# A change to a kernel

A Trainium2 kernel in raw Bass. Each change is traced through the code before it is run; then its result is given, and at the end why.

## The inputs

The reference program's inputs, by name, type and shape:

~~~text
x: float32 [32, 32, 512]
cond_128: float32 [32, 128]
fside_S_0: float32 [32]
L0_cond_weight: float32 [32, 8, 9]
L0_cond_c_weight: float32 [32, 128]
L0_ffn_w_gate: float32 [8, 170, 64]
L0_ffn_w_up: float32 [8, 170, 64]
L0_ffn_w_down: float32 [8, 64, 170]
L1_cond_W0: float32 [128, 128]
L1_cond_b0: float32 [128]
L1_cond_W1: float32 [128, 128]
L1_cond_b1: float32 [128]
L1_cond_W2: float32 [128, 8]
L1_cond_b2: float32 [8]
L1_cond_weight: float32 [8, 32, 32, 1]
L1_cond_bias_k: float32 [8, 32]
L1_ffn_gate_w: float32 [32, 512]
L1_ffn_expert_w: float32 [32, 512, 512]
L1_ffn_expert_b: float32 [32, 512]
~~~

## The kernel

This version passes the check below. Parts that the changes do not touch are left out, as marked.

~~~python
import concourse.bass as bass
from concourse import mybir
from contextlib import ExitStack
F32 = mybir.dt.float32
F32R = mybir.dt.float32r
BF16 = mybir.dt.bfloat16
I32 = mybir.dt.int32
U32 = mybir.dt.uint32
ALU = mybir.AluOpType
ACT = mybir.ActivationFunctionType
AX = mybir.AxisListType
P = 128
NB, CH, D = 32, 32, 512
TOK = NB * CH
NT = TOK // P
NPT = P // CH
R = D // P
TAPS = 9
QW = P + 2
OCT = 8
IN8, HID8, OUT8 = D // OCT, 170, D // OCT
OB = P // OCT
HC = -(-HID8 // OB)
HALF = TOK // 2
TPH = NT // 2
BW = HC * IN8
KC = 8
E = 32
DC = D // P
U = 8
NW = 2 * U
EARLY, MIDDLE = 3, 12
LAG = 5
XU = 2
G0 = E // U - 1
CHUNKS = TOK // P
XMAX = 16
PADROW = 1 << 20
C_ID, C_IO, C_MK, C_TRI, C_THR, C_ONE = 0, 128, 160, 164, 196, 204
CF_W = C_ONE + P
B_UP, B_ONE = 0, P
CB_W = 2 * P
GROUPS = {
    "nets": (("cond", NB), ("cwt", CH), ("w0", P), ("w1", P), ("w2", KC), ("b01", 2), ("rows", CH + KC)),
    "mix": (("perm", OCT * P // 2), ("wrep", CH * KC), ("bkr", KC)),
    "kept": (("cbf", CB_W // 2), ("gwt", DC * E), ("rec", NT * 2 * 4)),
}
NETS, MIX, KEPT = (sum(w for _, w in GROUPS[g]) for g in ("nets", "mix", "kept"))
def split(ap, group):
    out, at = [], 0
    for _, w in GROUPS[group]:
        out.append(ap[:, at:at + w])
        at += w
    return out
def build_adaln_ffn(nc, a):
    ctx = ExitStack()
    with ctx:
        def dram(name, shape, dt):
            return nc.dram_tensor(name, shape, dt, kind="Internal").ap()
# ... lines 60 to 63 left out
        def region(size):
            at = cur[0]
            cur[0] += -(-size // 32) * 32
            assert cur[0] <= nc.sbuf_usable_end, (cur[0], nc.sbuf_usable_end)
            return at
        def put(name, shape, dt, at):
            return nc.alloc_sbuf_tensor_at(name, shape, dt, offset=at)
        def own(name, shape, dt):
            n = 4 if dt != BF16 else 2
            for s in shape[1:]:
                n *= s
            return put(name, shape, dt, region(n))
        class Cursor:
            def __init__(self, at, size):
                self.at, self.end = at, at + size
            def put(self, name, shape, dt):
                n = 4 if dt != BF16 else 2
                for s in shape[1:]:
                    n *= s
                t = put(name, shape, dt, self.at)
                self.at += -(-n // 32) * 32
                assert self.at <= self.end, name
                return t
        MB = R * HC * P * 4
        YB = R * TOK * 4
# ... lines 89 to 106 left out
        su = Cursor(r_h, 2 * HC * HALF * 4)
        xp = su.put("xp", [P, NB, QW], F32)
        base = su.put("base", [P, 3, BW], F32)
        wc = su.put("wc", [P, 3, P], F32)
        nets = su.put("nets", [P, NETS], F32)
        cb = su.put("cb", [P, NB, CH], F32)
# ... lines 113 to 121 left out
        perm, wrep, bkr = split(mix[:], "mix")
        perm = perm.bitcast(BF16).rearrange("p (k o) -> p k o", k=OCT)
        wrep = wrep.rearrange("p (o k) -> p o k", k=KC)
        prod = sw.put("prod", [P, CH, KC], F32)
# ... lines 126 to 164 left out
        before = own("before", [E, XMAX], F32)
        lst = own("lst", [1, 2 * XMAX + 1 + XMAX], F32)
        todo = own("todo", [1, 2 * XMAX + 1], I32)
        bank = [ctx.enter_context(nc.psum_tensor(f"bank{i}", [P, 512], F32)) for i in range(8)]
        CONV = bank[0:2]
        CBB = bank[2:4]
        PG, PU = bank[2:4], bank[5:7]
        PD = (bank[4], bank[7])
        G, UU, DN = bank[0:2], bank[2:4], bank[5:7]
        BY, BT = bank[4], bank[7]
        XT, RS = bank[0:2], bank[2:4]
        def LG(j):
            return DN[0] if j == TPH - 1 else G[0]
        def PS(j):
            return DN[0] if j in (TPH - 2, TPH - 1) else UU[0]
        def sem(name):
            return ctx.enter_context(nc.semaphore(name))
        wc_in, cf_in, nets_in, mix_in, sel_in, kept_in, eb_in, base_in = (
            sem(s) for s in ("wc_in", "cf_in", "nets_in", "mix_in", "sel_in", "kept_in", "eb_in", "base_in"))
        XPG = (0, 1, 2, 4, 8)
        xp_in = [sem(f"xp_in{g}") for g in range(len(XPG) - 1)]
        acc_in = sem("acc_in")
        pads_in = sem("pads_in")
        w_in = [sem(f"w_in{b}") for b in range(NW)]
        dve_chain, act_chain = sem("dve_chain"), sem("act_chain")
        ctx_mm, diag_done, cb_mm, cb_done = (sem(s) for s in ("ctx_mm", "diag_done", "cb_mm", "cb_done"))
        h1_mm, h1_done, h2_mm, h2_done = (sem(s) for s in ("h1_mm", "h1_done", "h2_mm", "h2_done"))
        att_mm, att_max, att_exp, att_done = (sem(s) for s in ("att_mm", "att_max", "att_exp", "att_done"))
        attx_mm, attx_done, mix_done = (sem(s) for s in ("attx_mm", "attx_done", "mix_done"))
        asum_done, scale_mm, tern_done = (sem(s) for s in ("asum_done", "scale_mm", "tern_done"))
        pg_mm, pg_done, pu_mm, pu_done, pd_mm, pd_done = (sem(s) for s in ("pg_mm", "pg_done", "pu_mm", "pu_done", "pd_mm", "pd_done"))
        conv_mm, convt_done, y0hi_done, y0lo_done = (sem(s) for s in ("conv_mm", "convt_done", "y0hi_done", "y0lo_done"))
        g_mm, u_mm, silu_done, h_done, hhi_done, hlo_done = (sem(s) for s in ("g_mm", "u_mm", "silu_done", "h_done", "hhi_done", "hlo_done"))
        d_mm, acc_done = sem("d_mm"), sem("acc_done")
        y_mm, y_done, yt_mm, yt_done, lg_mm = (sem(s) for s in ("y_mm", "y_done", "yt_mm", "yt_done", "lg_mm"))
        y_stored = [sem(f"y_stored{i}") for i in range(2)]
        gap_done, th_done, choice_done, pos_mm, slots_done, combt_done, eb_mm, acc2_done = (
            sem(s) for s in ("gap_done", "th_done", "choice_done", "pos_mm", "slots_done", "combt_done", "eb_mm", "acc2_done"))
        recs_out = sem("recs_out")
        cnt_mm, more_done, incl_mm, before_done, list_mm, todo_done = (
            sem(s) for s in ("cnt_mm", "more_done", "incl_mm", "before_done", "list_mm", "todo_done"))
        rec_in = [sem(f"rec_in{b}") for b in range(U)]
        yg_in = [sem(f"yg_in{b}") for b in range(U)]
        res_out = sem("res_out")
        yg_zero, pool_steps, sp_steps = sem("yg_zero"), sem("pool_steps"), sem("sp_steps")
        xt_mm, xt_done, r_mm, res_done = (sem(s) for s in ("xt_mm", "xt_done", "r_mm", "res_done"))
        out_base = sem("out_base")
        ident = cf[:, C_ID:C_ID + P]
        iota = cf[:, C_IO:C_IO + E]
        bmask = cf[:, C_MK:C_MK + NPT]
        ones = cf[:, C_ONE:C_ONE + P]
        block = ctx.enter_context(nc.Block())
        @block.sync
        def _(sp):
            sp.dma_start(wc[:], a["wc"]).then_inc(wc_in, 16)
            for n, (g0, g1) in enumerate(zip(XPG, XPG[1:])):
                sp.dma_start(xp[:, NPT * g0:NPT * g1], a["xp"][:, NPT * g0:NPT * g1]).then_inc(xp_in[n], 16)
                if n == 0:
                    sp.dma_start(base[:], a["base"]).then_inc(base_in, 16)
            sp.dma_start(sel[:], a["sel"]).then_inc(sel_in, 16)
            sp.dma_start(kept[:], a["kept"]).then_inc(kept_in, 16)
            sp.dma_start(eb[:], a["eb"]).then_inc(eb_in, 16)
            sp.dma_start(acc[:], a["x"].rearrange("(j p) d -> p j d", p=P)).then_inc(acc_in, 16)
            sp.dma_start(slots.rearrange("(c p e) w -> p c (e w)", p=P, e=E),
                         a["pads"].unsqueeze(1).to_broadcast([P, CHUNKS + 1, 4 * E])).then_inc(pads_in, 16)
            def load_w(e, b):
                for h_ in range(2):
                    sp.dma_start(wbuf[b][:, 2 * h_:2 * h_ + 2],
                                 a["w"][bass.ds(e, 1), :, 2 * h_:2 * h_ + 2].rearrange("a p c d -> p (a c) d")).then_inc(w_in[b], 16)
            def load_rec(chunk, e, b):
                sp.dma_start(rect[:, b], slots_v[bass.ds(chunk, 1), :, bass.ds(e, 1), :].rearrange("c p e w -> (c p) (e w)")).then_inc(rec_in[b], 16)
            sp.wait_ge(pd_mm, OCT)
            sp.wait_ge(mix_done, NT)
            for t in range(EARLY):
                load_w(t, t)
            def store_y(j):
                sp.wait_ge(y_done, j + 1)
                sp.dma_start(y_tab[P * j:P * (j + 1)], yv[:, j % 2]).then_inc(y_stored[j % 2], 16)
            def store_base(j):
                sp.wait_ge(acc2_done, j + 1)
                sp.dma_start(a["out"][P * j:P * (j + 1)], acc[:, j]).then_inc(out_base, 16)
            for j in range(NT):
                if j == TPH:
                    sp.wait_ge(u_mm, 2 * HC)
                    sp.wait_ge(g_mm, 2 * HC)
                if j >= TPH:
                    for t in range(EARLY, MIDDLE):
                        if (t - EARLY) * TPH // (MIDDLE - EARLY) == j - TPH:
                            load_w(t, t)
                store_y(j)
# ... lines 255 to 298 left out
        def _(pool):
            for g in range(NT):
                pool.wait_ge(y0hi_done, g + 1)
                nc.gpsimd.tensor_tensor(y0lo[:, :, P * g:P * (g + 1)], convt[:, g % 2], y0hi[:, :, P * g:P * (g + 1)].bitcast(F32), ALU.subtract).then_inc(y0lo_done, 1)
            pool.wait_ge(pads_in, 16)
            pool.wait_ge(kept_in, 16)
            for j in range(NT):
                pool.wait_ge(slots_done, j + 1)
                for k in range(2):
                    pool.indirect_dma_start(out=slots, out_offset=bass.IndirectOffsetOnAxis(ap=sid[:, j, k:k + 1], axis=0),
                                            in_=rec[:, j, k], in_offset=None).then_inc(recs_out, 16)
            pool.wait_ge(d_mm, NT)
            for b in range(U):
                nc.gpsimd.memset(yg[b][:], 0.0).then_inc(yg_zero, 1)
            pool.wait_ge(yg_zero, U)
            for i in range(2):
                pool.wait_ge(y_stored[i], NT // 2 * 16)
            last_token, last_row = pool.to_reg(TOK - 1), pool.to_reg(TOK + P - 1)
            def gather(n, b, used=None):
                pool.wait_ge(rec_in[b], n * 16)
                if used is not None:
                    pool.wait_ge(xt_mm, used)
                pool.sem_inc(pool_steps, 1)
                pool.indirect_dma_start(out=yg[b][:], out_offset=None, in_=y_tab,
                                        in_offset=bass.IndirectOffsetOnAxis(ap=rect[:, b, 0:1].bitcast(U32), axis=0),
                                        bounds_check=last_token, oob_is_err=False).then_inc(yg_in[b], 16)
            def scatter(t, b):
                pool.wait_ge(res_done, t + 1)
                if not (isinstance(t, int) and t == 0):
                    pool.wait_ge(res_out, t * 16)
                pool.sem_inc(pool_steps, 1)
                pool.indirect_dma_start(out=a["out"], out_offset=bass.IndirectOffsetOnAxis(ap=rect[:, b, 1:2].bitcast(U32), axis=0),
                                        in_=res[b][:], in_offset=None, compute_op=ALU.add,
                                        bounds_check=last_row).then_inc(res_out, 16)
            for t in range(U):
                gather(1, t)
                if t == LAG:
                    pool.wait_ge(out_base, 16 * (NT + 1))
                if t >= LAG:
                    scatter(t - LAG, t - LAG)
            with pool.Fori(0, G0) as g:
                for u in range(U):
                    gather(g + 2, u, g * U + (u + 1))
                    scatter(g * U + (U + u - LAG), (u - LAG) % U)
            for u in range(XU):
                gather(G0 + 2, u, E + u - U + 1)
                scatter(E + u - LAG, (u - LAG) % U)
            for t in range(E + XU - LAG, E + XU):
                scatter(t, t % U)
            pool.wait_ge(todo_done, 1)
            bodies = pool.value_load(todo[0:1, 2 * XMAX:2 * XMAX + 1], min_val=0, max_val=XMAX // XU - 1)
            with pool.If(bodies > 0):
                with pool.Fori(1, bodies + 1) as g:
                    for u in range(XU):
                        gather(g + (G0 + 2), u, g * XU + (E + u - XU + 1))
                    for u in range(XU):
                        scatter(g * XU + (E + u), u)
        @block.scalar
        def _(act):
            chain = [0]
            def link(ins):
                chain[0] += 1
                ins.then_inc(act_chain, 1)
                act.wait_ge(act_chain, chain[0])
            act.dma_start(nets[:], a["nets"]).then_inc(nets_in, 16)
            act.dma_start(cf[:], a["cf"]).then_inc(cf_in, 16)
            act.dma_start(mix[:], a["mix"]).then_inc(mix_in, 16)
            act.wait_ge(base_in, 16)
            for m in range(3):
                if m:
                    act.wait_ge(asum_done, m)
                nc.scalar.activation(low[:], base[:, m], ACT.Abs, accum_out=asum[:, m:m + 1]).then_inc(asum_done, 1)
            for hm, bcol, h, hd in ((h1_mm, 0, h1, h1_done), (h2_mm, 1, h2, h2_done)):
                act.wait_ge(hm, 1)
                nc.scalar.activation(h[:], BY[:, NB * bcol:NB * (bcol + 1)], ACT.Gelu, bias=b01[:, bcol:bcol + 1]).then_inc(hd, 1)
                if bcol == 0:
                    act.wait_ge(cb_mm, 1)
                    for h_ in range(2):
                        nc.scalar.activation(cb[:].rearrange("p n c -> p (n c)")[:, 512 * h_:512 * (h_ + 1)], CBB[h_][:], ACT.Copy).then_inc(cb_done, 1)
            def conv_hi(g):
                act.wait_ge(convt_done, g + 1)
                nc.scalar.activation(y0hi[:, :, P * g:P * (g + 1)], convt[:, g % 2], ACT.Copy).then_inc(y0hi_done, 1)
            def gate_table(k):
                act.wait_ge(pg_mm, k + 1)
                for h_ in range(2):
                    v = nc.scalar.activation(mg[:, 2 * h_:2 * h_ + 2, :, OB * k:OB * (k + 1)],
                                             PG[h_][:, 0:BW // 2].rearrange("p (r c o) -> p r c o", r=2, o=OB), ACT.Copy)
                v.then_inc(pg_done, 1)
            def down_table(k):
                act.wait_ge(pd_mm, k + 1)
                for h_, (c0, c1) in enumerate(((0, 6), (6, HC))):
                    v = nc.scalar.activation(md[:, c0:c1, OUT8 * k:OUT8 * (k + 1)],
                                             PD[h_][:, 0:(c1 - c0) * OUT8].rearrange("p (c o) -> p c o", o=OUT8), ACT.Copy)
                v.then_inc(pd_done, 1)
            conv_hi(0)
            for g in range(NT):
                gate_table(g)
                if g == 0:
                    conv_hi(1)
                if g + 2 < NT:
                    conv_hi(g + 2)
                if g == 1:
                    act.wait_ge(att_max, 1)
                    nc.scalar.activation(att[:], BY[0:NB, 64:64 + KC], ACT.Exp, bias=sm[:, 1:2], accum_out=sm[:, 2:3]).then_inc(att_exp, 1)
                if g == 4:
                    act.wait_ge(attx_mm, 1)
                    nc.scalar.activation(attx[:].rearrange("p g k -> p (g k)"), BT[:, 64:64 + NT * KC], ACT.Copy).then_inc(attx_done, 1)
            def silu(n):
                act.wait_ge(g_mm, n + 1)
                if n >= 2:
                    act.wait_ge(h_done, n - 1)
                nc.scalar.activation(stmp[:, n % 2], G[n % 2][:], ACT.Silu, scale=wsc[:, 0:1]).then_inc(silu_done, 1)
            def hid_hi(n):
                act.wait_ge(h_done, n + 1)
                nc.scalar.activation(hhi[:, n % HC], htmp[:, n % 2], ACT.Copy).then_inc(hhi_done, 1)
            def y_evac(j):
                act.wait_ge(y_mm, j + 1)
                if j == 0:
                    act.wait_ge(y0lo_done, NT)
                if j >= 2:
                    act.wait_ge(y_stored[j % 2], j // 2 * 16)
                    act.wait_ge(yt_mm, j - 1)
                nc.scalar.activation(yv[:, j % 2], BY[:], ACT.Identity, bias=aggb[:, j:j + 1]).then_inc(y_done, 1)
            def yt_evac(j):
                act.wait_ge(yt_mm, j + 1)
                if j >= 1:
                    act.wait_ge(lg_mm, j)
                nc.scalar.activation(yT[:].rearrange("p c t -> p (c t)"), BT[:], ACT.Copy).then_inc(yt_done, 1)
            def weight_tanh(j):
                act.wait_ge(gap_done, j + 1)
                nc.scalar.activation(th[:], gap[:], ACT.Tanh, scale=0.5).then_inc(th_done, 1)
            act.wait_ge(tern_done, 3)
            for half in range(2):
                for c in range(HC):
                    n = half * HC + c
                    silu(n)
                    if c >= 1:
                        hid_hi(n - 1)
                    if half == 0 and 1 <= c <= OCT:
                        down_table(c - 1)
                    if half == 1:
                        if c == 0:
                            y_evac(TPH - 1)
                        if c == 3:
                            yt_evac(TPH - 1)
                        if c == 6:
                            weight_tanh(TPH - 1)
                hid_hi(half * HC + HC - 1)
                for t in range(1, TPH):
                    j = half * TPH + t
                    y_evac(j - 1)
                    if t >= 2:
                        weight_tanh(j - 2)
                    yt_evac(j - 1)
                if half == 0:
                    weight_tanh(TPH - 2)
            y_evac(NT - 1)
            weight_tanh(NT - 2)
            yt_evac(NT - 1)
            weight_tanh(NT - 1)
            def evac(t, n, b, scattered=None):
                act.wait_ge(rec_in[b], n * 16)
                act.wait_ge(r_mm, t + 1)
                if scattered is not None:
                    act.wait_ge(res_out, scattered)
                nc.scalar.activation(res[b][:], RS[b % 2][:], ACT.Copy, scale=rect[:, b, 2:3].bitcast(F32)).then_inc(res_done, 1)
            for t in range(U):
                evac(t, 1, t)
            with act.Fori(0, G0) as g:
                for u in range(U):
                    evac(g * U + (U + u), g + 2, u, g * (16 * U) + 16 * (u + 1))
            for u in range(XU):
                evac(E + u, G0 + 2, u, 16 * (E + u - U + 1))
            act.wait_ge(todo_done, 1)
            bodies = act.value_load(todo[0:1, 2 * XMAX:2 * XMAX + 1], min_val=0, max_val=XMAX // XU - 1)
            with act.If(bodies > 0):
                with act.Fori(1, bodies + 1) as g:
# ... lines 476 to 478 left out
        def _(dve):
            chain = [0]
            def link(ins):
                chain[0] += 1
                ins.then_inc(dve_chain, 1)
                dve.wait_ge(dve_chain, chain[0])
# ... lines 485 to 488 left out
            dve.wait_ge(scale_mm, 1)
            nc.vector.tensor_scalar(wsc[:], BT[:, 32:35], 1.0 / (OCT * HID8 * IN8), None, ALU.mult).then_inc(dve_chain, 1)
            chain[0] += 1
            dve.wait_ge(dve_chain, chain[0])
            nc.vector.tensor_scalar(thr[:], wsc[:], 0.5, None, ALU.mult).then_inc(dve_chain, 1)
            nc.vector.tensor_scalar(nthr[:], wsc[:], -0.5, None, ALU.mult).then_inc(dve_chain, 1)
            nc.vector.tensor_tensor(sud[:], wsc[:, 1:2], wsc[:, 2:3], ALU.mult).then_inc(dve_chain, 1)
            chain[0] += 3
            dve.wait_ge(dve_chain, chain[0])
            def quantize(m):
                link(nc.vector.tensor_scalar(low[:], base[:, m], nthr[:, m:m + 1], None, ALU.is_lt))
                nc.vector.scalar_tensor_tensor(tern[:, m], base[:, m], thr[:, m:m + 1], low[:], ALU.is_gt, ALU.subtract).then_inc(tern_done, 1)
                dve.wait_ge(tern_done, m + 1)
            def conv_evac(g):
                dve.wait_ge(conv_mm, g + 1)
                if g == 0:
                    dve.wait_ge(cb_done, 2)
                if g >= 2:
                    dve.wait_ge(y0hi_done, g - 1)
                    dve.wait_ge(y0lo_done, g - 1)
                nc.vector.tensor_tensor(convt[:, g % 2].rearrange("p r (n c) -> p r n c", c=CH),
                                        CONV[g % 2][:].rearrange("p (n r c) -> p r n c", n=NPT, c=CH),
                                        cb[:, NPT * g:NPT * (g + 1)].unsqueeze(1).to_broadcast([P, R, NPT, CH]), ALU.add).then_inc(convt_done, 1)
            def up_table(k):
                dve.wait_ge(pu_mm, k + 1)
                for h_ in range(2):
                    v = nc.vector.tensor_copy(mu[:, 2 * h_:2 * h_ + 2, :, OB * k:OB * (k + 1)],
                                              PU[h_][:, 0:BW // 2].rearrange("p (r c o) -> p r c o", r=2, o=OB))
                v.then_inc(pu_done, 1)
            def mixed_kernel(t):
                link(nc.vector.tensor_tensor(prod[:], wrep, attx[:, t].unsqueeze(1).to_broadcast([P, CH, KC]), ALU.mult))
                link(nc.vector.tensor_reduce(aggt[:], prod[:], AX.X, ALU.add))
                nc.vector.tensor_tensor(bd[:, t].rearrange("p (b o) -> p b o", b=NPT),
                                        aggt[:].unsqueeze(1).to_broadcast([P, NPT, CH]),
                                        bmask.unsqueeze(2).to_broadcast([P, NPT, CH]), ALU.mult).then_inc(mix_done, 1)
                dve.wait_ge(mix_done, t + 1)
            quantize(0)
            conv_evac(0)
            quantize(1)
            conv_evac(1)
            for g in range(NT):
                up_table(g)
                if g + 2 < NT:
                    conv_evac(g + 2)
                if g == 0:
                    quantize(2)
                if g == 1:
                    dve.wait_ge(att_mm, 1)
                    link(nc.vector.reduce_max(sm[:, 0:1], BY[0:NB, 64:64 + KC], axis=AX.X))
                    nc.vector.tensor_scalar(sm[:, 1:2], sm[:, 0:1], -1.0, None, ALU.mult).then_inc(att_max, 1)
                if g == 2:
                    dve.wait_ge(att_exp, 1)
                    link(nc.vector.reciprocal(sm[:, 3:4], sm[:, 2:3]))
                    nc.vector.tensor_scalar(att[:], att[:], sm[:, 3:4], None, ALU.mult).then_inc(att_done, 1)
                if g == NT - 1:
                    dve.wait_ge(attx_done, 1)
                    dve.wait_ge(mix_in, 16)
                    link(nc.vector.tensor_tensor(prod[:, 0:NT, :], attx[:], bkr.unsqueeze(1).to_broadcast([P, NT, KC]), ALU.mult))
                    link(nc.vector.tensor_reduce(aggb[:], prod[:, 0:NT, :], AX.X, ALU.add))
            def hidden(n):
                dve.wait_ge(silu_done, n + 1)
                dve.wait_ge(u_mm, n + 1)
                if n >= 2:
                    dve.wait_ge(hhi_done, n - 1)
                    dve.wait_ge(hlo_done, n - 1)
                nc.vector.tensor_tensor(htmp[:, n % 2], UU[n % 2][:], stmp[:, n % 2], ALU.mult).then_inc(h_done, 1)
            def hid_lo(n):
                dve.wait_ge(hhi_done, n + 1)
                nc.vector.tensor_tensor(hlo[:, n % HC], htmp[:, n % 2], hhi[:, n % HC].bitcast(F32), ALU.subtract).then_inc(hlo_done, 1)
            def acc_evac(j):
                if j == 0:
                    dve.wait_ge(acc_in, 16)
                dve.wait_ge(d_mm, j + 1)
                nc.vector.scalar_tensor_tensor(acc[:, j], DN[j % 2][:], sud[:, 0:1], acc[:, j], ALU.mult, ALU.add).then_inc(acc_done, 1)
            def choose(j):
                dve.wait_ge(lg_mm, j + 1)
                link(nc.vector.max(mx[:], LG(j)[:, 0:E]))
                nc.vector.tensor_tensor(gap[:], mx[:, 0:1], mx[:, 1:2], ALU.subtract).then_inc(gap_done, 1)
                link(nc.vector.max_index(ix[:], mx[:], LG(j)[:, 0:E]))
                for k in range(2):
                    link(nc.vector.tensor_scalar(oh[:, k], iota, ix[:, k:k + 1], None, ALU.is_equal))
                link(nc.vector.tensor_tensor(amat[:, j], oh[:, 0], oh[:, 1], ALU.add))
            def weigh(j):
                dve.wait_ge(th_done, j + 1)
                for k, s in ((0, 0.5), (1, -0.5)):
                    link(nc.vector.tensor_scalar(rec[:, j, k, 2:3].bitcast(F32), th[:], s, 0.5, ALU.mult, ALU.add))
                link(nc.vector.tensor_scalar(comb[:], oh[:, 0], rec[:, j, 0, 2:3].bitcast(F32), None, ALU.mult))
                nc.vector.scalar_tensor_tensor(comb[:], oh[:, 1], rec[:, j, 1, 2:3].bitcast(F32), comb[:], ALU.mult, ALU.add).then_inc(choice_done, 1)
            def place(j):
                dve.wait_ge(pos_mm, j + 1)
                nc.vector.tensor_copy(combT[:], PS(j)[0:E, 64:64 + P]).then_inc(combt_done, 1)
                link(nc.vector.scalar_tensor_tensor(lg[:], PS(j)[:, E:2 * E], float(E), iota, ALU.mult, ALU.add))
                for k in range(2):
                    link(nc.vector.scalar_tensor_tensor(junk[:], iota, ix[:, k:k + 1], lg[:], ALU.is_equal, ALU.mult, accum_out=sidf[:, k:k + 1]))
                nc.vector.tensor_copy(sid[:, j], sidf[:]).then_inc(slots_done, 1)
                dve.wait_ge(slots_done, j + 1)
            def add_bias(j):
                dve.wait_ge(eb_mm, j + 1)
                nc.vector.tensor_tensor(acc[:, j], acc[:, j], BT[:], ALU.add).then_inc(acc2_done, 1)
            dve.wait_ge(kept_in, 16)
            for half in range(2):
                for c in range(HC):
                    n = half * HC + c
                    hidden(n)
                    if c >= 1:
                        hid_lo(n - 1)
                    if half == 0 and 1 <= c <= NT:
                        mixed_kernel(c - 1)
                    if half == 1:
                        if c == 2:
                            place(TPH - 2)
# ... lines 600 to 607 left out
                        if c == 10:
                            add_bias(TPH - 1)
                hid_lo(half * HC + HC - 1)
                for t in range(TPH):
                    j = half * TPH + t
                    if t >= 2:
                        choose(j - 2)
# ... lines 615 to 617 left out
                    acc_evac(j)
                if half == 0:
                    choose(TPH - 2)
                    weigh(TPH - 2)
# ... lines 622 to 629 left out
            def xt_evac(i, u, first=False):
                dve.wait_ge(xt_mm, i + 1)
                if not first:
                    dve.wait_ge(r_mm, i - 1)
                nc.vector.tensor_copy(xT[u % 2][:].rearrange("p c t -> p (c t)"), XT[u % 2][:]).then_inc(xt_done, 1)
            xt_evac(0, 0, True)
            xt_evac(1, 1, True)
            dve.wait_ge(cnt_mm, 1)
            link(nc.vector.tensor_copy(cnt[:], BY[0:E, 0:1]))
            nc.vector.tensor_scalar(junk[0:E, 0:8], cf[0:E, C_THR:C_THR + 8], cnt[:, 0:1], 0.0, ALU.is_lt, ALU.add, accum_out=more[:]).then_inc(more_done, 1)
            dve.wait_ge(incl_mm, 1)
            link(nc.vector.tensor_copy(incl[:], BY[0:E, 0:1]))
            nc.vector.tensor_scalar(before[:], iota[0:E, 0:XMAX], incl[:, 0:1], None, ALU.is_ge).then_inc(before_done, 1)
            dve.wait_ge(list_mm, 1)
            ends = lst[:, 2 * XMAX + 1:]
            link(nc.vector.tensor_copy(lst[:, 0:2 * XMAX + 1], BY[0:1, 0:2 * XMAX + 1]))
            link(nc.vector.tensor_scalar(ends, lst[:, 0:XMAX], float(E), None, ALU.is_ge))
            link(nc.vector.tensor_tensor(lst[:, 0:XMAX], lst[:, 0:XMAX], ends, ALU.subtract))
            link(nc.vector.scalar_tensor_tensor(lst[:, XMAX:2 * XMAX], iota[0:1, 0:XMAX], 1.0, lst[:, XMAX:2 * XMAX], ALU.add, ALU.subtract))
            link(nc.vector.scalar_tensor_tensor(junk[0:1, 0:XMAX], ends, float(CHUNKS), lst[:, XMAX:2 * XMAX], ALU.mult, ALU.max))
            link(nc.vector.tensor_copy(lst[:, XMAX:2 * XMAX], junk[0:1, 0:XMAX]))
            link(nc.vector.tensor_scalar(junk[0:1, 0:XMAX // XU - 1], cf[0:1, C_IO + XU:C_IO + XMAX:XU], lst[:, 2 * XMAX:2 * XMAX + 1], 0.0, ALU.is_lt, ALU.add,
                                         accum_out=lg[0:1, 0:1]))
            nc.vector.tensor_copy(todo[:, 2 * XMAX:2 * XMAX + 1], lg[0:1, 0:1]).then_inc(dve_chain, 1)
            chain[0] += 1
            link(nc.vector.tensor_copy(todo[:, 0:2 * XMAX], lst[:, 0:2 * XMAX]))
            nc.vector.engine_nop().then_inc(todo_done, 1)
            for t in range(2, U):
                xt_evac(t, t)
            with dve.Fori(0, G0) as g:
                for u in range(U):
                    xt_evac(g * U + (U + u), u)
            for u in range(XU):
                xt_evac(E + u, u)
            bodies = dve.value_load(todo[0:1, 2 * XMAX:2 * XMAX + 1], min_val=0, max_val=XMAX // XU - 1)
            with dve.If(bodies > 0):
                with dve.Fori(1, bodies + 1) as g:
                    for u in range(XU):
                        xt_evac(g * XU + (E + u), u)
        @block.tensor
        def _(pe):
            mm = nc.tensor.matmul
            def conv(g):
                if g in XPG:
                    pe.wait_ge(xp_in[XPG.index(g)], 16)
                if g >= 2:
                    pe.wait_ge(convt_done, g - 1)
                for b in range(NPT):
                    for s in range(3):
                        v = mm(CONV[g % 2][:, P * b:P * (b + 1)], xp[:, NPT * g + b, s:s + P], wc[:, s], start=(s == 0), stop=(s == 2))
                v.then_inc(conv_mm, 1)
            def table(k, m, banks, made, used):
                if k >= 1:
                    pe.wait_ge(used, k)
                cut = BW // 2 if m < 2 else 6 * OUT8
                for h_, (c0, c1) in enumerate(((0, cut), (cut, BW))):
                    v = mm(banks[h_][:, 0:c1 - c0], perm[:, k], tern[:, m, c0:c1], start=True, stop=True)
                v.then_inc(made, 1)
            pe.wait_ge(wc_in, 16)
            conv(0)
            pe.wait_ge(nets_in, 16)
            pe.wait_ge(cf_in, 16)
            mm(BT[0:NB, 0:CH], cond, cwt, start=True, stop=False)
            mm(BT[0:NB, 0:CH], ones[0:1, 0:NB], rows[0:1, 0:CH], start=False, stop=True).then_inc(ctx_mm, 1)
            mm(BY[:, 0:NB], w0s, cond, start=True, stop=True).then_inc(h1_mm, 1)
            conv(1)
            pe.wait_ge(diag_done, 1)
            pe.wait_ge(asum_done, 3)
            mm(BT[:, 32:35], ones, asum[:], start=True, stop=True).then_inc(scale_mm, 1)
            for h_ in range(2):
                v = mm(CBB[h_][:], ones[0:NB, :], diag[:].rearrange("b n c -> b (n c)")[:, 512 * h_:512 * (h_ + 1)], start=True, stop=True)
            v.then_inc(cb_mm, 1)
            pe.wait_ge(h1_done, 1)
            mm(BY[:, NB:2 * NB], w1s, h1[:], start=True, stop=True).then_inc(h2_mm, 1)
            pe.wait_ge(cb_done, 2)
            pe.wait_ge(mix_in, 16)
            for g in range(NT):
                if g == 0:
                    pe.wait_ge(tern_done, 1)
                table(g, 0, PG, pg_mm, pg_done)
                if g + 2 < NT:
                    conv(g + 2)
                if g == 0:
                    pe.wait_ge(tern_done, 2)
                table(g, 1, PU, pu_mm, pu_done)
                if g == 0:
                    pe.wait_ge(h2_done, 1)
                    mm(BY[0:NB, 64:64 + KC], h2[:], w2s, start=True, stop=False)
                    mm(BY[0:NB, 64:64 + KC], ones[0:1, 0:NB], rows[0:1, CH:CH + KC], start=False, stop=True).then_inc(att_mm, 1)
                if g == 3:
                    pe.wait_ge(sel_in, 16)
                    pe.wait_ge(att_done, 1)
                    for t in range(NT):
                        v = mm(BT[:, 64 + KC * t:64 + KC * (t + 1)], sel[:, t], att[:], start=True, stop=True)
                    v.then_inc(attx_mm, 1)
            pe.wait_ge(pg_done, OCT)
            pe.wait_ge(pu_done, OCT)
            def hidden(n, half):
                c = n % HC
                if n % HC == 0:
                    pe.wait_ge(y0hi_done, (half + 1) * TPH)
                    pe.wait_ge(y0lo_done, (half + 1) * TPH)
                for banks, tab, used, made in ((G, mg, silu_done, g_mm), (UU, mu, h_done, u_mm)):
                    if n >= 2:
                        pe.wait_ge(used, n - 1)
                    for r in range(R):
                        for part, y in enumerate((y0hi, y0lo)):
                            v = mm(banks[n % 2][:], tab[:, r, c], y[:, r, HALF * half:HALF * (half + 1)],
                                   start=(r == 0 and part == 0), stop=(r == R - 1 and part == 1))
                    v.then_inc(made, 1)
            issued = {"yt": 0, "bias": 0}
            def y(j):
                pe.wait_ge(acc_done, j + 1)
                if j >= 1:
                    pe.wait_ge(y_done, j)
                mm(BY[:], bd[:, j], acc[:, j], start=True, stop=True).then_inc(y_mm, 1)
            def bank_read():
                if issued["yt"]:
                    pe.wait_ge(yt_done, issued["yt"])
                if issued["bias"]:
                    pe.wait_ge(acc2_done, issued["bias"])
            def yt(j):
                pe.wait_ge(y_done, j + 1)
                bank_read()
                for c in range(DC):
                    v = nc.tensor.transpose(BT[:, P * c:P * (c + 1)], yv[:, j % 2, P * c:P * (c + 1)], ident)
                v.then_inc(yt_mm, 1)
                issued["yt"] += 1
            def logits(j):
                pe.wait_ge(yt_done, j + 1)
                if j >= 1:
                    pe.wait_ge(choice_done, j)
                if j == TPH - 1:
                    pe.wait_ge(slots_done, j)
                for c in range(DC):
                    v = mm(LG(j)[:, 0:E], yT[:, c], gwt[:, c], start=(c == 0), stop=(c == DC - 1))
                v.then_inc(lg_mm, 1)
            def positions(j):
                pe.wait_ge(choice_done, j + 1)
                if j >= 1:
                    pe.wait_ge(slots_done, j)
                for t in range(j):
                    mm(PS(j)[:, E:2 * E], cbf[:, B_ONE:B_ONE + P], amat[:, t], start=(t == 0), stop=False)
                mm(PS(j)[:, E:2 * E], cbf[:, B_UP:B_UP + P], amat[:, j], start=(j == 0), stop=True)
                nc.tensor.transpose(PS(j)[0:E, 64:64 + P], comb[:], ident).then_inc(pos_mm, 1)
            def bias(j):
                pe.wait_ge(combt_done, j + 1)
                if j == 0:
                    pe.wait_ge(eb_in, 16)
                bank_read()
                mm(BT[:], combT[:], eb[:], start=True, stop=True).then_inc(eb_mm, 1)
                issued["bias"] += 1
            L = TPH - 1
            beside_hidden = {0: (y, L), 1: (positions, L - 1), 2: (yt, L), 3: (bias, L - 1), 4: (logits, L), 7: (positions, L), 9: (bias, L)}
            def beside_down(j):
                t = j % TPH
                return {**({1: (y, j - 1), 4: (yt, j - 1), 8: (logits, j - 1)} if t >= 1 else {}),
                        **({6: (positions, j - 2), 10: (bias, j - 2)} if t >= 2 else {})}
            def down(j):
                half, t = divmod(j, TPH)
                if j >= 2:
                    pe.wait_ge(acc_done, j - 1)
# ... lines 792 to 794 left out
                for c in range(HC):
                    if t == 0:
                        pe.wait_ge(hhi_done, half * HC + c + 1)
                        pe.wait_ge(hlo_done, half * HC + c + 1)
                    for part, h in enumerate((hhi, hlo)):
                        v = mm(DN[j % 2][:], h[:, c, P * t:P * (t + 1)], md[:, c], start=(c == 0 and part == 0), stop=(c == HC - 1 and part == 1))
                    if c == HC - 1:
                        v.then_inc(d_mm, 1)
                    if c in steps:
                        step, tile = steps[c]
                        step(tile)
            for half in range(2):
                for c in range(HC):
                    if half == 1 and c == 1:
                        pe.wait_ge(choice_done, TPH - 1)
                    hidden(half * HC + c, half)
                    if half == 0 and c < OCT:
                        if c == 0:
                            pe.wait_ge(attx_done, 1)
                            pe.wait_ge(tern_done, 3)
                        table(c, 2, PD, pd_mm, pd_done)
                    if half == 1 and c in beside_hidden:
                        step, tile = beside_hidden[c]
                        step(tile)
                pe.wait_ge(pd_done, OCT)
                for t in range(TPH):
                    down(half * TPH + t)
            y(NT - 1)
            positions(NT - 2)
# ... lines 824 to 828 left out
            def transposes(t, n, b, first=False):
                pe.wait_ge(yg_in[b], n * 16)
                if not first:
                    pe.wait_ge(xt_done, t - 1)
                for c in range(DC):
                    v = nc.tensor.transpose(XT[b % 2][:, P * c:P * (c + 1)], yg[b][:, P * c:P * (c + 1)], ident)
                v.then_inc(xt_mm, 1)
            def product(t, n, b, first=False):
                pe.wait_ge(xt_done, t + 1)
                pe.wait_ge(w_in[b], n * 32)
                if not first:
                    pe.wait_ge(res_done, t - 1)
                for c in range(DC):
                    v = mm(RS[b % 2][:], xT[b % 2][:, c], wbuf[b][:, c], start=(c == 0), stop=(c == DC - 1))
                v.then_inc(r_mm, 1)
            transposes(0, 1, 0, True)
            for j in range(NT):
                v = mm(BY[0:E, 0:1], amat[:, j], cbf[:, B_ONE:B_ONE + 1], start=(j == 0), stop=(j == NT - 1))
            v.then_inc(cnt_mm, 1)
            transposes(1, 1, 1, True)
            product(0, 1, 0, True)
            pe.wait_ge(more_done, 1)
            mm(BY[0:E, 0:1], cf[0:E, C_TRI:C_TRI + E], more[:], start=True, stop=True).then_inc(incl_mm, 1)
            pe.wait_ge(before_done, 1)
            mm(BY[0:1, 0:XMAX], ones[0:E, 0:1], before[:], start=True, stop=True)
            mm(BY[0:1, XMAX:2 * XMAX], more[:], before[:], start=True, stop=True)
            mm(BY[0:1, 2 * XMAX:2 * XMAX + 1], more[:], ones[0:E, 0:1], start=True, stop=True).then_inc(list_mm, 1)
            for t in range(2, U):
                transposes(t, 1, t)
# ... lines 858 to 860 left out
            with pe.Fori(0, G0) as g:
                for u in range(U):
                    if u < U - 1:
                        transposes(g * U + (U + u + 1), g + 2, u + 1)
                    else:
                        transposes(g * U + (2 * U), g + 3, 0)
                    product(g * U + (U + u), g + 1, U + u)
# ... lines 868 to 879 left out
def layouts(i):
# ... lines 881 to 883 left out
    out = {}
    xp = np.zeros((R, CH, NB, QW), f)
    xp[:, :, :, 1:1 + P] = x.reshape(NB, CH, P, R).transpose(3, 1, 0, 2)
    out["xp"] = xp.reshape(P, NB, QW)
    out["x"] = x.reshape(TOK, D)
    cw = i["L0_cond_weight"]
    per = CH // 4
    wc = np.zeros((R, CH, 3, R, CH), f)
    for s in range(R):
        for d in range(3):
            for r in range(R):
                tap = 4 * (d - 1) + s - r + 4
                if 0 <= tap < TAPS:
                    for co in range(CH):
                        g0 = co // per * per
                        wc[s, g0:g0 + per, d, r, co] = cw[co, :, tap]
    out["wc"] = wc.reshape(P, 3, P)
    def hidden_pad(w, axis):
        shape = list(w.shape)
        shape[axis] = HC * OB
        p = np.zeros(shape, f)
        p[tuple(slice(0, n) for n in w.shape)] = w
        return p
    base = np.zeros((P, 3, BW), f)
    for m, k in enumerate(("L0_ffn_w_gate", "L0_ffn_w_up")):
        w = hidden_pad(i[k], 1).reshape(OCT, HC * OB, OB, R)
        base[:, m] = w.transpose(0, 2, 3, 1).reshape(P, BW)
    w = hidden_pad(i["L0_ffn_w_down"], 2).reshape(OCT, OUT8, HC, OB)
    base[:, 2] = w.transpose(0, 3, 2, 1).reshape(P, BW)
    out["base"] = base
# ... lines 914 to 918 left out
    o["wrep"] = np.tile(i["L1_cond_weight"][..., 0].transpose(2, 1, 0), (NPT, 1, 1))
    o["bkr"] = np.tile(i["L1_cond_bias_k"].T, (NPT, 1))
# ... lines 921 to 923 left out
    def bf16_bits(v):
        return (np.ascontiguousarray(v).view(np.uint32) >> 16).astype(np.uint16).reshape(P, -1).view(f)
    sel = np.zeros((NB, NT, P), f)
    for b in range(NB):
        sel[b, b // NPT, b % NPT * CH:(b % NPT + 1) * CH] = 1
    out["sel"] = sel
    S = np.zeros((OCT, OCT, OCT), f)
    S[0, 0, 0] = 1
    for n in range(1, OCT):
        S[0, n, n] = S[n, 0, n] = 1
        S[n, n, 0] = -1
    for t in ((1, 2, 3), (1, 4, 5), (1, 7, 6), (2, 4, 6), (2, 5, 7), (3, 4, 7), (3, 6, 5)):
        for v in range(3):
            p_, q_, r_ = t[v], t[(v + 1) % 3], t[(v + 2) % 3]
            S[p_, q_, r_], S[q_, p_, r_] = 1, -1
    perm = np.zeros((OCT, OB, OCT, OCT, OB), f)
    for j in range(OCT):
        for n in range(OCT):
            for k in range(OCT):
                for d in range(OB):
                    perm[j, d, k, n, d] = S[j, n, k]
    o["perm"] = bf16_bits(perm.reshape(P, OCT, P))
    cf = np.zeros((P, CF_W), f)
    cf[:, C_ID:C_ID + P] = np.eye(P)
    cf[:, C_IO:C_IO + E] = np.arange(E)
    cf[:, C_MK:C_MK + NPT] = np.arange(P)[:, None] // CH == np.arange(NPT)
    cf[0:E, C_TRI:C_TRI + E] = np.triu(np.ones((E, E)))
    cf[:, C_THR:C_THR + 8] = np.append(np.arange(1, CHUNKS) * P, 2 * TOK)
# ... lines 952 to 966 left out
    out["pads"] = pads.reshape(P, E * 4)
    return {k: np.ascontiguousarray(v) for k, v in out.items()}
def kernel(**inputs):
    import numpy as np
    import concourse.bacc as bacc
    from concourse.bass_utils import run_bass_kernel_spmd
    arrays = layouts({k: np.asarray(v) for k, v in inputs.items()})
    nc = bacc.Bacc("TRN2", target_bir_lowering=False, num_devices=1)
    a = {k: nc.dram_tensor(f"in_{k}", v.shape, mybir.dt.from_np(v.dtype), kind="ExternalInput").ap() for k, v in arrays.items()}
    a["out"] = nc.dram_tensor("out", (TOK + P, D), F32, kind="ExternalOutput").ap()
    build_adaln_ffn(nc, a)
    r = run_bass_kernel_spmd(nc, [{f"in_{k}": v for k, v in arrays.items()}], core_ids=[0])
    return r.results[0]["out"][0:TOK].reshape(NB, CH, D)
~~~

## The check

Each version is built for the chip and then run in the instruction-level simulator with its race detector on. The run must end, and the outputs must be finite and agree with the reference within bounds. A version can fail by a data race, a semaphore race, a deadlock, NaN or inf, wrong values, a read of memory that it has not written, or a refusal by the build. The simulator fills memory that was never written with NaN and refuses most reads of bytes that still belong to an earlier tile.

## Change 1, to the kernel above

~~~diff
--- before.py
+++ after.py
@@ -214,6 +214,12 @@
         bmask = cf[:, C_MK:C_MK + NPT]
         ones = cf[:, C_ONE:C_ONE + P]
         block = ctx.enter_context(nc.Block())
+        TABLES = 2 * OCT
+        BATCHES = [(g, b) for g in range(2, NT) for b in range(NPT)]
+        def batches_by(i):
+            return min(len(BATCHES), (i + 1) * len(BATCHES) // (TABLES - 1))
+        CONV_BESIDE = {i // 2: BATCHES[batches_by(i) - 1][0] if BATCHES[batches_by(i) - 1][1] == NPT - 1 else BATCHES[batches_by(i) - 1][0] - 1
+                       for i in range(TABLES) if batches_by(i) // NPT > batches_by(i - 1) // NPT}
         @block.sync
         def _(sp):
             sp.dma_start(wc[:], a["wc"]).then_inc(wc_in, 16)
@@ -395,8 +401,8 @@
                 gate_table(g)
                 if g == 0:
                     conv_hi(1)
-                if g + 2 < NT:
-                    conv_hi(g + 2)
+                if g in CONV_BESIDE:
+                    conv_hi(CONV_BESIDE[g])
                 if g == 1:
                     act.wait_ge(att_max, 1)
                     nc.scalar.activation(att[:], BY[0:NB, 64:64 + KC], ACT.Exp, bias=sm[:, 1:2], accum_out=sm[:, 2:3]).then_inc(att_exp, 1)
@@ -431,11 +437,11 @@
             for half in range(2):
                 for c in range(HC):
                     n = half * HC + c
+                    if half == 0 and 1 <= c <= OCT:
+                        down_table(c - 1)
                     silu(n)
                     if c >= 1:
                         hid_hi(n - 1)
-                    if half == 0 and 1 <= c <= OCT:
-                        down_table(c - 1)
                     if half == 1:
                         if c == 0:
                             y_evac(TPH - 1)
@@ -528,8 +534,8 @@
             conv_evac(1)
             for g in range(NT):
                 up_table(g)
-                if g + 2 < NT:
-                    conv_evac(g + 2)
+                if g in CONV_BESIDE:
+                    conv_evac(CONV_BESIDE[g])
                 if g == 0:
                     quantize(2)
                 if g == 1:
@@ -669,15 +675,15 @@
         @block.tensor
         def _(pe):
             mm = nc.tensor.matmul
-            def conv(g):
-                if g in XPG:
+            def conv(g, b):
+                if b == 0 and g in XPG:
                     pe.wait_ge(xp_in[XPG.index(g)], 16)
-                if g >= 2:
+                if b == 0 and g >= 2:
                     pe.wait_ge(convt_done, g - 1)
-                for b in range(NPT):
-                    for s in range(3):
-                        v = mm(CONV[g % 2][:, P * b:P * (b + 1)], xp[:, NPT * g + b, s:s + P], wc[:, s], start=(s == 0), stop=(s == 2))
-                v.then_inc(conv_mm, 1)
+                for s in range(3):
+                    v = mm(CONV[g % 2][:, P * b:P * (b + 1)], xp[:, NPT * g + b, s:s + P], wc[:, s], start=(s == 0), stop=(s == 2))
+                if b == NPT - 1:
+                    v.then_inc(conv_mm, 1)
             def table(k, m, banks, made, used):
                 if k >= 1:
                     pe.wait_ge(used, k)
@@ -686,13 +692,15 @@
                     v = mm(banks[h_][:, 0:c1 - c0], perm[:, k], tern[:, m, c0:c1], start=True, stop=True)
                 v.then_inc(made, 1)
             pe.wait_ge(wc_in, 16)
-            conv(0)
+            for b in range(NPT):
+                conv(0, b)
             pe.wait_ge(nets_in, 16)
             pe.wait_ge(cf_in, 16)
             mm(BT[0:NB, 0:CH], cond, cwt, start=True, stop=False)
             mm(BT[0:NB, 0:CH], ones[0:1, 0:NB], rows[0:1, 0:CH], start=False, stop=True).then_inc(ctx_mm, 1)
             mm(BY[:, 0:NB], w0s, cond, start=True, stop=True).then_inc(h1_mm, 1)
-            conv(1)
+            for b in range(NPT):
+                conv(1, b)
             pe.wait_ge(diag_done, 1)
             pe.wait_ge(asum_done, 3)
             mm(BT[:, 32:35], ones, asum[:], start=True, stop=True).then_inc(scale_mm, 1)
@@ -703,15 +711,13 @@
             mm(BY[:, NB:2 * NB], w1s, h1[:], start=True, stop=True).then_inc(h2_mm, 1)
             pe.wait_ge(cb_done, 2)
             pe.wait_ge(mix_in, 16)
-            for g in range(NT):
-                if g == 0:
-                    pe.wait_ge(tern_done, 1)
-                table(g, 0, PG, pg_mm, pg_done)
-                if g + 2 < NT:
-                    conv(g + 2)
-                if g == 0:
-                    pe.wait_ge(tern_done, 2)
-                table(g, 1, PU, pu_mm, pu_done)
+            for g in range(OCT):
+                for m, banks, made, used in ((0, PG, pg_mm, pg_done), (1, PU, pu_mm, pu_done)):
+                    if g == 0:
+                        pe.wait_ge(tern_done, m + 1)
+                    table(g, m, banks, made, used)
+                    for tile, b in BATCHES[batches_by(2 * g + m - 1):batches_by(2 * g + m)]:
+                        conv(tile, b)
                 if g == 0:
                     pe.wait_ge(h2_done, 1)
                     mm(BY[0:NB, 64:64 + KC], h2[:], w2s, start=True, stop=False)
~~~

### Trace

1. The diff, hunk by hunk.
 - New Python names TABLES, BATCHES, batches_by and CONV_BESIDE. Build time only.
 - ACT: `conv_hi(g + 2)` becomes `conv_hi(CONV_BESIDE[g])`. It touches convt, y0hi, convt_done and y0hi_done.
 - ACT: `down_table(c - 1)` moves ahead of `silu(n)`. It touches banks 4 and 7, md, pd_mm and pd_done.
 - DVE: `conv_evac(g + 2)` becomes `conv_evac(CONV_BESIDE[g])`. It touches CONV banks 0 and 1, cb, convt, conv_mm and convt_done.
 - PE: `conv(g, b)` issues one batch of three matmuls; waits only at b == 0, increment only at b == 3.
 - PE: the first two tiles become loops over b.
 - PE: the table loop is rebuilt, with conv batches placed after each of 16 tables.

2. Constants: TOK = 1024, NT = 8, NPT = 4, OCT = 8, HC = 11. BATCHES holds 24 entries, tiles 2 to 7. batches_by(i) = (i+1)*24//15 gives, for i = -1..15: 0, 1, 3, 4, 6, 8, 9, 11, 12, 14, 16, 17, 19, 20, 22, 24, 24. All 24 are issued once. Multiples of 4 are reached at i = 2, 4, 7, 9, 12, 14, so CONV_BESIDE = {1:2, 2:3, 3:4, 4:5, 6:6, 7:7}. Each tile 2..7 is evacuated once, in order, on both DVE and ACT.

3. Do the PE batches keep their waits? `if b == 0 and g in XPG` waits for tiles 0, 1, 2 and 4; tile 3 is inside the 2:4 load and tiles 5 to 7 inside 4:8. `if b == 0 and g >= 2: pe.wait_ge(convt_done, g - 1)` frees the bank before batch 0, and later batches follow on PE. Each batch completes its own start/stop group before the next start in that bank. The PSUM page says a start clears bits and not data, so finished columns survive. Intervening tables write banks 2, 3, 5 and 6. conv_mm reaches g+1 after batch 3, and matmuls complete in program order, so `conv_evac` reads whole tiles.

4. Can the table loop deadlock? PE order by table: conv_mm 3 after table(1,0), 4 after (2,0), 5 after (3,1), 6 after (4,1), 7 after (6,0), 8 after (7,0).
 DVE order: up0, quantize(2), up1, evac2, max, up2, evac3, normalise, up3, evac4, up4, evac5, up5, up6, evac6, up7, evac7.
 First trip: conv(2,0) needs convt_done 1 from conv_evac(0), before the DVE loop. table(1,1) needs pu_done 1, up0.
 Middle: conv(5,0) after table(4,0) needs convt_done 4, evac3, which needs conv_mm 4 and y0hi_done 2, y0lo_done 2; ACT gives conv_hi(1) at g = 0. table(4,1) needs up3, behind evac3 and att_exp. ACT reaches Exp after conv_hi(2), which needs evac2 and conv_mm 3. No circle.
 Last: conv(7,0) after table(6,1) needs evac5, conv_mm 6, already issued. table(7,1) needs pu_done 7, up6, ahead of evac6. evac7 needs conv_mm 8, issued after table(7,0), and y0hi_done 6, conv_hi(5) at ACT g = 4. The attx step at PE g = 3 needs att_done, behind evac3. All progress.

5. Does moving `down_table` block anything? At c = 1 ACT waits for pd_mm 1, set by table(0,2) after hidden(0); that table waits only attx_done and tern_done. hidden(2) waits silu_done 1, issued at c = 0. table(2,2) waits pd_done 2 from down_table(1), at ACT c = 2, behind silu(1) and hid_hi(0), which need hidden(1) and h_done 1. At c = 8, down_table(7) needs pd_mm 8, and table(7,2) needs pd_done 7, earlier on ACT. The destination md and its banks are the same, so this move is harmless.

6. What freed banks 0 and 1 for the FFN? `G = bank[0:2]` is the same memory as `CONV = bank[0:2]`. Before `hidden`, PE waits `pg_done >= 8` and `pu_done >= 8`, then at n = 0 `y0hi_done >= 4` and `y0lo_done >= 4`. In the old DVE order conv_evac(7) stood at g = 5, ahead of up_table(7), so pu_done 8 covered the last reads of both banks.

7. Does pu_done 8 still cover them? conv_evac(6) runs at g = 6, before up_table(7), so bank 0 is covered. conv_evac(7) now runs at g = 7 after `up_table(g)`, so `v.then_inc(pu_done, 1)` reaches 8 before it. It reads `CONV[g % 2]` = bank 1, all 512 columns on 128 partitions.

8. Does another wait order it before the PE write of bank 1? pg_done 8 comes from gate_table(7), placed before `conv_hi(7)`; ACT by then has passed only conv_hi(6), convt_done 7. y0hi_done and y0lo_done at 4 cover tiles 0 to 3. PE waits convt_done only up to 6, for conv(7,0). After hidden(0) comes table(0,2), waiting attx_done 1 (ACT g = 4) and tern_done 3 (quantize(2) at DVE g = 0), both earlier. Then hidden(1): `if n % HC == 0` is false and `if n >= 2` is false, so it has no wait. Its first matmul writes `G[1]` = bank 1 with start. The waits on silu_done, h_done and pd_done come later, at hidden(2) and table(1,2). These waits are all printed.

9. Would timing hide it? hidden(0) streams 16 matmuls of 512 columns, several microseconds, and conv_evac(7) is one Vector op of roughly 0.7 µs, so values probably stay right. That is no ordering: the engines are synchronised only by semaphores, and the PSUM page calls TensorE write with VectorE read on one bank and quadrant a collision. Nothing places the DVE read before the PE write.

10. Other overlays: cb is read by conv_evac(7) and lies in the r_h area. ACT writes to hidden storage follow its conv_hi(7), which waits convt_done 8; DVE's own, in `hid_lo`, wait `hhi_done`, which ACT increments after its conv_hi(7). hidden(0) and hidden(1) read only y0hi/y0lo tiles 0 to 3. Bank 3, used by UU[1], is covered by pg_done 8. The region layout is partly left out, and so is `down`; neither bears on step 8.

11. Weighing: no deadlock, build refusal or wrong index was found. The fault is the missing edge between conv_evac(7)'s read of bank 1 and hidden(1)'s write of it, present on every schedule. The race detector should report it, most likely before any wrong value appears. The forecast is a data race on PSUM.

Verdict before the run: it fails with a data race (chance of passing: 8 in 100).

### Result

The version failed with a data race.

~~~text
PsumBankConflict: PSUM bank conflict (core 0): PE WRITE(bank1) and the earlier DVE READ(bank1) both use PSUM bank 1, partitions 0-31, and nothing orders them: the earlier instruction is DVE instruction #39 and engine PE is only synchronized with DVE instructions through #38.
Prior Instruction I-1503 : DVE TensorTensor wait:S[y0lo_done]>=6 out=[dt.float32@convt_76_set+512:[[1024, 128], [1, 512]]] in=[dt.float32@bank1_set:[[512, 128], [32, 4], [128, 4], [1, 32]], dt.float32@cb_65_set+896:[[1024, 128], [0, 4], [1, 128]]] op=AluOpType.add  update:S[convt_done]++1
Current Instruction I-2335 :  PE Matmult out=[dt.float32@bank1_set:[[512, 128], [1, 512]]] in=[dt.float32r@y0hi_51_set:[[4096, 128], [1, 512]], dt.float32r@mg_49_set+128:[[5632, 128], [1, 128]]] start_tensor_calc=True stop_tensor_calc=False tile_size=(128, 128) tile_position=(0, 0) 
~~~

## Trying a fix

Steps 7 and 8 found this: DVE #39 is conv_evac(7), reading bank1 at convt_done's eighth step, and #38 is up_table(7), covered by pu_done. PE I-2335 is hidden(1). It needs convt_done >= NT there; hidden(0) writes bank 0, already covered.

~~~diff
--- before.py
+++ after.py
@@ -733,4 +733,6 @@
             def hidden(n, half):
                 c = n % HC
+                if n == 1:
+                    pe.wait_ge(convt_done, NT)
                 if n % HC == 0:
                     pe.wait_ge(y0hi_done, (half + 1) * TPH)
~~~

The eighth convt_done increment comes from conv_evac(7) itself, so the wait orders its read before hidden(1) writes bank 1. conv_evac(7) needs conv_mm 8, y0hi_done 6 and y0lo_done 6, none of which depends on hidden(1), so no circle forms. convt_done ends at 8, so the count is reachable. What remains is a second fault in storage laid out by left-out lines, possibly exposed by the earlier down_table; none is visible. Chance of passing: 90 in 100.

The patched version passed the check.

The pass confirms that the wait orders the reported pair and deadlocks nowhere in the check; the patched version was not run on a chip. It cures the fault and gives up only the overlap of `hidden(1)` with the last evacuation; the spread batches stay. On DVE, `conv_evac(CONV_BESIDE[g])` before `up_table(g)` would also let `pu_done` 8 cover the read, but that was not run. No run tested the `down_table` hunk alone.

## Why change 1 failed

The rule comes from the message, which names the bank and partitions 0-31: two engines that use the same 32-partition quadrant of one PSUM bank need an ordering edge between them. Before the change, DVE's program order supplied it through a semaphore counting another instruction: the last evacuation stood ahead of `up_table(7)`, so waiting for the table also waited for the read. A chip is exposed too: an overlap raises `PSUM_COLLISION` and can corrupt the read. Whether `hidden(0)` usually lasts long enough to hide it was not run.

The trace in hindsight. The forecast was right. Step 8 decided it, after step 7 placed the last `pu_done` increment before `conv_evac(7)`.

Step 1 overcounts: the last slice of `BATCHES` is empty, so batches follow 15 of the 16 tables, as step 2's counts show; nothing turned on it.

The recount agrees with the numbers in steps 2 and 9: `batches_by` reaches multiples of 4 at i = 2, 4, 7, 9, 12 and 14, and `hidden(0)` issues 2 × 4 × 2 = 16 matmuls.

The patched version, one wait longer, settles for the check the deadlock questions of steps 4 and 5 and, with that wait in place, the overlay questions of step 10, where the region layout was left out. Step 9's view that values "probably stay right" is a timing estimate that no run measured.

To carry over. When an evacuation moves later in an engine's program, check whether the semaphore that released its PSUM bank to the next user was incremented by a different instruction that it used to precede. Check every alias of the bank, including the next stage's first use of each buffer, where a guard such as `if n >= 2` skips the wait.
